# A change to a kernel

A Trainium2 kernel in raw Bass. Each change is traced through the code before it is run; then its result is given, and at the end why.

## The inputs

From the reference program:

~~~python
kernel_name = 'mk_gnn_ffn_d1_gnn_r32_2652e0'
~~~

The reference program's inputs, by name, type and shape:

~~~text
x: float32 [50000, 256]
src: int32 [50000]
dst: int32 [50000]
L0_gnn_W1: float32 [256, 256]
L0_gnn_b1: float32 [256]
L0_gnn_W2: float32 [256, 256]
L0_gnn_b2: float32 [256]
L0_ffn_sW1: float32 [256, 256]
L0_ffn_sb1: float32 [256]
L0_ffn_sW2: float32 [256, 128]
L0_ffn_sb2: float32 [128]
L0_ffn_sW3: float32 [128, 256]
L0_ffn_sb3: float32 [256]
L0_ffn_eW1: float32 [4, 256, 128]
L0_ffn_eb1: float32 [4, 128]
L0_ffn_eW2: float32 [4, 128, 64]
L0_ffn_eb2: float32 [4, 64]
L0_ffn_eW3: float32 [4, 64, 256]
L0_ffn_eb3: float32 [4, 256]
L0_ffn_gW: float32 [256, 4]
L0_ffn_gb: float32 [4]
~~~

## The kernel

This version passes the check below. Parts that the changes do not touch are left out, as marked.

~~~python
from contextlib import ExitStack
import numpy as np
import concourse.bass as bass
from concourse import mybir
F32, F32R, F16, I32 = mybir.dt.float32, mybir.dt.float32r, mybir.dt.float16, mybir.dt.int32
ALU = mybir.AluOpType
ACT = mybir.ActivationFunctionType
AX = mybir.AxisListType
P = 128
N = 50000
E = 50000
D = 256
FT = D // P
GN = 500
NG = N // GN
SP_ = 125
NS = GN // SP_
EQ = 5
CAP = EQ * P
NT = NG * EQ
EP = 125
EC = E // EP
CB = 5
BK = 5
STR = BK * CB
# ... lines 26 to 29 left out
LOW = 32
# ... lines 31 to 33 left out
NX = 4
H1T = 6
H2T = 3
NB3 = 14
# ... lines 38 to 40 left out
RND = 12582912.0
def build(nc, x, src, dst, w1t, w2t, b12, wl1, bl1, wl2, bl2, wl3, b3, gw, gb,
          ident, bases16, upper16, iota16, iota, selg, tie, out, agg_x, cnt_x):
    with ExitStack() as ctx:
        def sem(name):
            return ctx.enter_context(nc.semaphore(name))
        def sb(name, shape, dt, c=ctx):
            return c.enter_context(nc.sbuf_tensor(name, shape, dt))
        bank = [ctx.enter_context(nc.psum_tensor(f"bank{b}", [P, 512], F32)) for b in range(8)]
        ident_sb = sb("ident_sb", [P, P], F32)
        iota_sb = sb("iota_sb", [P, GN], F32)
        bias12 = sb("bias12", [P, NS, D], F32)
        bl1_sb = sb("bl1_sb", [P, H1T], F32)
        bl2_sb = sb("bl2_sb", [P, H2T], F32)
        gb_sb = sb("gb_sb", [P, NX], F32)
        tie_sb = sb("tie_sb", [P, NX, NX], F32)
        half_neg = sb("half_neg", [P, EQ], F32)
        ones_r = sb("ones_r", [P, 8], F32R)
        zeros_r = sb("zeros_r", [P, 8], F32R)
# ... lines 60 to 64 left out
        gw_hl = sb("gw_hl", [P, 2, FT, 8], F32R)
        b3_r = sb("b3_r", [NB3, D], F32R)
        selg_r = sb("selg_r", [NB3, 2, P], F32R)
# ... lines 68 to 70 left out
        s_passed = sem("lone_waits_passed")
        def wait_alone(eng, on, value):
            eng.wait_ge(on, value)
            if not isinstance(value, int):
                eng.sem_inc(s_passed, 1)
        s_w = sem("weights_loaded")
# ... lines 77 to 148 stand in the diff
            ones16 = sb("ones16", [EP, EP + 1], F16, c1)
            zero16 = sb("zero16", [EP, GN], F16, c1)
            ei = sb("ei", [EP, 2, EC], I32, c1)
            ef = sb("ef", [EP, 2, EC], F32, c1)
            t0 = sb("t0", [EP, EC], F32, c1)
            t1 = sb("t1", [EP, EC], F32, c1)
            t2 = sb("t2", [EP, EC], F32, c1)
            grp = sb("grp", [EP, EC], F32, c1)
            grp16 = sb("grp16", [EP, EC], F16, c1)
            src_pat = sb("src_pat", [EP, EC], I32, c1)
            src_val = sb("src_val", [EP, EC], F32, c1)
            col16 = sb("col16", [EP, EC], F16, c1)
            rank = sb("rank", [EP, EC], F32, c1)
            slot16 = sb("slot16", [EP, EC], F16, c1)
            tcol = sb("tcol", [EP, EC], F32, c1)
# ... lines 164 to 172 stand in the diff
            s_c0 = sem("sort_constants_loaded")
            s_oh = sem("group_onehots_ready")
            s_one = sem("ones_ready")
            s_tot = sem("stream_totals_ready")
            s_base = sem("stream_bases_ready")
            s_run = sem("running_prefix_ready")
            s_pre = sem("prefix_in_psum")
            s_prod = sem("prefix_selected")
            s_rank = sem("ranks_ready")
            def dve_steps(dve):
                count = [0]
                def step(ins):
                    ins.then_inc(s_c, 1)
                    count[0] += 1
                    dve.wait_ge(s_c, count[0])
                return step
            with nc.Block() as block:
                @block.sync
                def _(sp):
                    sp.dma_start(ei[:, 0], src).then_inc(s_edge_in, 16)
                    sp.dma_start(ei[:, 1], dst).then_inc(s_edge_in, 16)
# ... lines 194 to 199 stand in the diff
                    dve.memset(ones16[:], 1.0).then_inc(s_one, 1)
                    dve.memset(zero16[:], 0.0).then_inc(s_one, 1)
                    dve.memset(base[:, 0], 0.0).then_inc(s_base, 1)
                    dve.wait_ge(s_edge_in, 32)
                    step(dve.tensor_copy(ef[:], ei[:]))
                    step(dve.tensor_scalar(t0[:], ef[:, 0], 1.0 / GN, -0.499, ALU.mult, ALU.add))
                    step(dve.tensor_scalar(grp[:], t0[:], RND, RND, ALU.add, ALU.subtract))
                    step(dve.tensor_copy(grp16[:], grp[:]))
                    dve.wait_ge(s_c0, 48)
                    for k in range(NIT):
                        a = slice(k * STR, (k + 1) * STR)
                        dve.tensor_tensor(
# ... lines 212 to 217 stand in the diff
                    step(dve.tensor_scalar(t2[:], t0[:], RND, RND, ALU.add, ALU.subtract))
                    step(dve.scalar_tensor_tensor(out=t0[:], in0=t2[:], scalar=-float(NS),
                                                  in1=t1[:], op0=ALU.mult, op1=ALU.add))
                    step(dve.tensor_scalar(t1[:], t0[:], float(SP_), 1.0, ALU.mult, ALU.add))
                    step(dve.tensor_tensor(col16[:], t1[:], t2[:], ALU.add))
                    step(dve.tensor_scalar(t0[:], ef[:, 1], HALF_SRC - 0.5, float(NEG_UP),
                                           ALU.is_gt, ALU.mult))
# ... lines 225 to 229 left out
                    for s_ in range(STR):
                        dve.wait_ge(s_tot, s_ // CB + 1)
                        dve.tensor_tensor(
                            base[:, s_ + 1], base[:, s_],
# ... lines 234 to 242 stand in the diff
                                             scalar=-float(LOW), in1=base[LR:EP + 1, 0:STR],
                                             op0=ALU.mult, op1=ALU.add).then_inc(s_run, BK)
                    dve.nop().then_inc(s_prod, BK)
# ... lines 246 to 257 stand in the diff
                            if b:
                                selected(b - 1)
                        selected(BK - 1)
                    dve.wait_ge(s_rank, NIT * BK)
                    step(dve.tensor_reduce(tmax[:, 0:1], base[0:1, STR], AX.X, ALU.max))
                    step(dve.tensor_scalar(tmax[:, 1:2], tmax[:, 0:1], 1.0 / CAP, 0.4995,
                                           ALU.mult, ALU.add))
                    step(dve.tensor_scalar(tmax[:, 2:3], tmax[:, 1:2], RND, RND, ALU.add,
                                           ALU.subtract))
                    step(dve.tensor_copy(rounds_sb[:], tmax[:, 2:3]))
                @block.tensor
                def _(pe):
# ... lines 270 to 278 left out
                    with pe.Fori(0, NIT - 2) as it:
                        pe.wait_ge(s_oh, it + 2)
# ... lines 281 to 286 left out
                    pe.wait_ge(s_base, STR + 2)
                    with pe.Fori(0, NIT) as it:
                        for b in range(BK):
                            n = it * BK + b
                            at = it * STR + b * CB
                            run = run16[:, b * CB:(b + 1) * CB].rearrange("p c g -> p (c g)")
                            o = bank[b][0:EP + 1, 0:CB * NG]
                            pe.wait_ge(s_prod, n + 1)
                            pe.wait_ge(s_run, n + 1)
# ... lines 296 to 303 stand in the diff
                            act.copy(run16[LR:EP + 1, b * CB:(b + 1) * CB]
                                     .rearrange("p c g -> p (c g)"),
                                     bank[b][LR:EP + 1, 0:CB * NG]).then_inc(s_run, 1)
            c_oh.close()
            rows1 = sb("slot_oh", [EP, UNR, CB, P], F16, c1)
            rowsv = sb("slot_val", [EP, UNR, 2, CB, P], F16, c1)
            cols1 = sb("cols1", [EP, UNR, CB, NT], F16, c1)
            tpat = sb("tpat", [P, NT], I32, c1)
            tsrc = sb("tsrc", [P, NT], F32, c1)
            tneg = sb("tneg", [P, NT], F32, c1)
            rank_r = sb("rank_r", [EP, EC], F32, c1)
            class TableSems:
                def __init__(self, tag, ahead):
                    self.ahead = ahead
                    self.step = sem(tag + "table_step")
                    self.row1 = sem(tag + "slot_onehots_ready")
                    self.rowv = sem(tag + "slot_sources_ready")
                    self.rowc = sem(tag + "slot_columns_ready")
                    self.col = sem(tag + "table_onehots_ready")
                    self.added = sem(tag + "table_chunks_added")
                    self.sums = sem(tag + "table_sums_done")
                    self.out = sem(tag + "table_written")
            NB = NTI * UNR
            def table_vector(dve, T, r, rk):
                steps = [0]
                def step(ins):
                    ins.then_inc(T.step, 1)
                    steps[0] += 1
                    if steps[0] < 7:
                        dve.wait_ge(T.step, r * 7 + steps[0])
                    else:
                        wait_alone(dve, T.step, r * 7 + 7)
# ... lines 336 to 346 left out
                with dve.Fori(0, NTI) as it:
                    for u in range(UNR):
                        at = it * (UNR * CB) + u * CB
                        dve.wait_ge(T.added, r * (NB + UNR) + it * UNR + (u + 1))
# ... lines 351 to 375 left out
            def table_pool(pool, T, r):
                with pool.Fori(0, NTI) as it:
                    for u in range(UNR):
                        at = it * (UNR * CB) + u * CB
                        pool.wait_ge(T.row1, r * NB + it * UNR + (u + 1))
                        pool.tensor_tensor(
                            rowsv[:, u, 1], rows1[:, u],
                            col16[:, bass.ds(at, CB)].unsqueeze(2)
                            .to_broadcast([EP, CB, P]), ALU.mult).then_inc(T.rowc, 1)
            def table_scalar(act, T, r):
                with act.Fori(0, NTI) as it:
                    for u in range(UNR):
                        act.wait_ge(T.row1, r * NB + it * UNR + (u + 1))
# ... lines 389 to 414 left out
            with ExitStack() as cx:
# ... lines 416 to 428 left out
                R = {n: sem("more_" + n) for n in
                     "zeros cleared slots gathered stats rstd vector split sums out added".split()}
                with nc.Block() as block:
                    @block.sync
                    def _(sp):
                        rounds = sp.value_load(rounds_sb[0:1, 0:1], min_val=1, max_val=E // CAP + 1)
                        with sp.If(rounds > 1):
                            sp.wait_ge(R["zeros"], 2)
                            with sp.Fori(0, NG) as g:
                                sp.dma_start(agg_x[bass.ds(g, 1)][0],
                                             r_sum[:].rearrange("p f n -> p (f n)"))\
                                  .then_inc(R["cleared"], 16)
                                sp.dma_start(cnt_x[bass.ds(g, 1)][0], r_cnt[:])\
                                  .then_inc(R["cleared"], 16)
                            sp.wait_ge(R["cleared"], 32 * NG)
                    @block.gpsimd
                    def _(pool):
                        rounds = pool.value_load(rounds_sb[0:1, 0:1], min_val=1,
                                                 max_val=E // CAP + 1)
                        with pool.If(rounds > 1):
                            pool.wait_ge(R["cleared"], 32 * NG)
                            with pool.Fori(0, rounds - 1) as r:
                                table_pool(pool, TX, r)
                                wait_alone(pool, TX.out, r * 9 + 10)
                                with pool.Fori(0, NG) as g:
# ... lines 454 to 472 left out
                                    pool.dma_start(agg_x[bass.ds(g, 1)][0],
                                                   r_sum[:].rearrange("p f n -> p (f n)"),
                                                   accum_op=ALU.add).then_inc(R["added"], 16)
                                    pool.dma_start(cnt_x[bass.ds(g, 1)][0], r_cnt[:],
                                                   accum_op=ALU.add).then_inc(R["added"], 16)
                                    wait_alone(pool, R["added"], n * 32 + 32)
                    @block.vector
                    def _(dve):
                        rounds = dve.value_load(rounds_sb[0:1, 0:1], min_val=1,
                                                max_val=E // CAP + 1)
                        with dve.If(rounds > 1):
                            dve.memset(r_sum[:], 0.0).then_inc(R["zeros"], 1)
                            dve.memset(r_cnt[:], 0.0).then_inc(R["zeros"], 1)
                            dve.memset(r_rows[:], 0.0).then_inc(R["split"], 1)
                            dve.tensor_copy(rank_r[:], rank[:]).then_inc(R["split"], 1)
                            dve.nop().then_inc(TX.out, 1)
                            dve.wait_ge(R["split"], 2)
                            with dve.Fori(0, rounds - 1) as r:
                                dve.tensor_scalar(rank_r[:], rank_r[:], -float(CAP), None,
                                                  ALU.add).then_inc(R["split"], 1)
                                dve.wait_ge(R["split"], r * (NG + 1) + 3)
# ... lines 494 to 497 left out
                                    def step(ins, k=1):
                                        ins.then_inc(R["vector"], 1)
                                        steps[0] += 1
                                        if k:
                                            dve.wait_ge(R["vector"], n * VS + steps[0])
# ... lines 503 to 535 left out
                    def _(pe):
# ... lines 537 to 559 left out
                    def _(act):
                        rounds = act.value_load(rounds_sb[0:1, 0:1], min_val=1,
                                                max_val=E // CAP + 1)
                        with act.If(rounds > 1):
                            with act.Fori(0, rounds - 1) as r:
                                table_scalar(act, TX, r)
            T0 = TableSems("", 0)
            with nc.Block() as block:
                @block.vector
                def _(dve):
                    table_vector(dve, T0, 0, rank)
                @block.gpsimd
                def _(pool):
                    table_pool(pool, T0, 0)
                @block.scalar
                def _(act):
                    table_scalar(act, T0, 0)
                @block.tensor
                def _(pe):
                    table_tensor(pe, T0, 0)
        with ExitStack() as c2:
# ... lines 581 to 612 left out
            e_mv = sb("e_mv", [P, EQ, 2], F32, c2)
# ... lines 614 to 616 left out
            ln = {}
            for k in (1, 2):
                ln[k] = dict(st=sb(f"l{k}_st", [SP_, NS, 6], F32, c2),
                             mv=sb(f"l{k}_mv", [SP_, NS, 2], F32, c2),
# ... lines 621 to 637 left out
            s_more = sem("more_sums_loaded")
            s_agf = sem("all_sums_ready")
            x_v = x.rearrange("(g p s) d -> g p s d", p=SP_, s=NS)
            out_v = out.rearrange("(g p s) d -> g p s d", p=SP_, s=NS)
            s_x = [sem(f"x_loaded{h}") for h in range(2)]
            s_rows = [sem(f"rows_gathered{h}") for h in range(2)]
            s_store = [sem(f"out_stored{h}") for h in range(2)]
# ... lines 645 to 653 left out
            S = {n: sem(n) for n in names}
            class G:
                def __init__(self, k, c):
                    self.k, self.c = k, c
                    self.h = c % 2
                def __add__(self, d):
                    return G(self.k, self.c + d)
                def at(self):
                    return self.k * 2 + self.c
                def n(self, per, done=0):
                    return self.k * (2 * per) + (self.c * per + done)
                def dma(self, per):
                    return self.k * per + (self.c // 2 + 1) * per
            def layernorm_pool(pool, g, k, mv, tag, per):
                n = mv.shape[1]
                pn = mv.shape[0]
                wait_alone(pool, S[f"{tag}_mv_ready"], g.n(per, per))
                L = ln[k] if k else dict(var=e_var, rstd=e_rstd)
                pool.tensor_scalar(L["var"][:], mv[:, :, 1], EPS, None,
                                   ALU.add).then_inc(S[f"{tag}_var_ready"], 1)
                pool.wait_ge(S[f"{tag}_var_ready"], g.n(1, 1))
                if tag == "e":
                    pool.wait_ge(S["e_norm_ready"], g.n(EQ))
                elif tag == "l1":
                    pool.wait_ge(S["xn_ready"], g.n(NS))
                else:
                    pool.wait_ge(S["x1n_ready"], g.n(NS))
                pool.tensor_tensor(L["rstd"][:], L["var"][:], half_neg[0:pn, 0:n],
                                   ALU.pow).then_inc(S[f"{tag}_rstd_ready"], 1)
            def gather(pool, g):
                pool.wait_ge(S["e_lo_ready"], g.n(1, -1)) if g.c >= 2 else None
                if g.c >= 2:
                    pool.wait_ge(s_rows[g.h], (g + -2).dma(16 * EQ))
                pool.tensor_copy(slots[g.h][:], src_of_slot[:, bass.ds(g.at() * EQ, EQ)])\
                    .then_inc(S["slots_copied"], 1)
                wait_alone(pool, S["slots_copied"], g.n(1, 1))
                for q in range(EQ):
                    pool.indirect_dma_start(
                        out=rows[g.h][:, q, :], out_offset=None, in_=x,
                        in_offset=bass.IndirectOffsetOnAxis(ap=slots[g.h][:, q:q + 1], axis=0),
                        bounds_check=N - 1, oob_is_err=False).then_inc(s_rows[g.h], 16)
            def edges_vector_a(dve, g):
                dve.wait_ge(s_rows[g.h], g.dma(16 * EQ))
                dve.wait_ge(S["e_var_ready"], g.n(1)) if g.c else None
                for q in range(EQ):
                    dve.bn_stats(e_st[:, q, :], rows[g.h][:, q, :]).then_inc(S["e_st_ready"], 1)
                wait_alone(dve, S["e_st_ready"], g.n(EQ, EQ))
                for q in range(EQ):
                    dve.bn_aggr(e_mv[:, q, :], e_st[:, q, :]).then_inc(S["e_mv_ready"], 1)
            def edges_vector_nb(dve, g):
                dve.wait_ge(S["e_rstd_ready"], g.n(1, 1))
# ... lines 705 to 711 stand in the diff
                    .then_inc(S["cols_copied"], 1)
                if g.c:
                    wait_alone(pool, S["agg_done"], g.n(3))
                wait_alone(pool, S["cols_copied"], g.n(1, 1))
# ... lines 716 to 722 stand in the diff
                                   ALU.add).then_inc(S["oh_sum_ready"], 1)
                pool.wait_ge(S["oh_sum_ready"], g.n(3, 1))
                pool.tensor_tensor(oh_four[:], oh_pair[:, 0], oh_pair[:, 1],
                                   ALU.add).then_inc(S["oh_sum_ready"], 1)
                pool.wait_ge(S["oh_sum_ready"], g.n(3, 2))
                if g.c:
                    pool.wait_ge(S["agg_done"], g.n(3))
                pool.tensor_tensor(oh_sum[:], e_oh[:, 4].bitcast(F32), oh_four[:],
                                   ALU.add).then_inc(S["oh_sum_ready"], 1)
            def edges_vector_lo(dve, g):
                dve.wait_ge(S["e_hi_ready"], g.n(1, 1))
                dve.tensor_tensor(e_lo[:], rows[g.h][:], e_hi[:].bitcast(F32),
                                  ALU.subtract).then_inc(S["e_lo_ready"], 1)
# ... lines 736 to 741 left out
            def edges_scalar_hi(act, g):
# ... lines 743 to 745 left out
                act.copy(e_hi[:], rows[g.h][:]).then_inc(S["e_hi_ready"], 1)
# ... lines 747 to 759 left out
            def ln1_vector_a(dve, g):
                dve.wait_ge(s_x[g.h], g.dma(16))
                if g.c:
                    dve.wait_ge(S["l1_var_ready"], g.n(1))
                for s in range(NS):
                    dve.bn_stats(ln[1]["st"][:, s, :], x_sb[g.h][:, s, :])\
                       .then_inc(S["l1_st_ready"], 1)
                wait_alone(dve, S["l1_st_ready"], g.n(NS, NS))
                for s in range(NS):
                    dve.bn_aggr(ln[1]["mv"][:, s, :], ln[1]["st"][:, s, :])\
                       .then_inc(S["l1_mv_ready"], 1)
            def ln1_vector_nb(dve, g):
                dve.wait_ge(S["l1_rstd_ready"], g.n(1, 1))
                dve.scalar_tensor_tensor(out=ln[1]["nb"][:], in0=ln[1]["mv"][:, :, 0], scalar=-1.0,
                                         in1=ln[1]["rstd"][:], op0=ALU.mult,
                                         op1=ALU.mult).then_inc(S["l1_nb_ready"], 1)
            def ln1_scalar(act, g):
                act.wait_ge(S["l1_nb_ready"], g.n(1, 1))
                act.wait_ge(S["xT_done"], g.n(2)) if g.c else None
                for s in range(NS):
                    act.activation(xn_sb[:, s, :], x_sb[g.h][:, s, :], ACT.Identity,
                                   bias=ln[1]["nb"][:, s:s + 1],
                                   scale=ln[1]["rstd"][:, s:s + 1]).then_inc(S["xn_ready"], 1)
# ... lines 783 to 788 left out
            def to_hi(act, dst, g, f, b, done, ready):
                act.wait_ge(S[done], g.n(2 if done != "agg_done" else 3, f + 1))
                act.copy(dst[:, f, :], bank[b][:, 0:GN]).then_inc(S[ready], 1)
            def to_lo(dve, dst, hi, g, f, b, hi_ready, ready):
                dve.wait_ge(S[hi_ready], g.n(2, f + 1))
                dve.tensor_tensor(dst[:, f, :], bank[b][:, 0:GN], hi[:, f, :].bitcast(F32),
                                  ALU.subtract).then_inc(S[ready], 1)
# ... lines 796 to 918 left out
            def step_scalar(act, i, more, front, back, prep):
                g, p = i + 1, i + 2
                def ag_high(f):
                    if f == 0 and g.c:
                        act.wait_ge(S["gnn_done"], g.n(2))
                    if more:
                        act.wait_ge(s_agf, g.n(FT, f + 1))
                        act.copy(ag_hi[:, f, :], agf_sb[:, f, :]).then_inc(S["agg_hi_ready"], 1)
# ... lines 927 to 935 left out
                if back:
                    act.wait_ge(S["lg_done"], i.n(1, 1))
                    act.copy(lgT_sb[:], bank[7][0:8, 0:GN]).then_inc(S["lgT_ready"], 1)
# ... lines 939 to 941 left out
                def h1_value(t):
# ... lines 943 to 947 left out
                    act.activation(h1f[t % NF1][:], bank[L1_BANKS[t]][:, 0:GN], ACT.Relu,
                                   bias=bl1_sb[:, t:t + 1]).then_inc(S["h1_relu_ready"], 1)
                def h1_high(t):
# ... lines 951 to 953 left out
                    act.copy(h1_hi[:, t, :], h1f[t % NF1][:]).then_inc(S["h1_hi_ready"], 1)
                if back:
# ... lines 956 to 967 left out
                    act.copy(wT_r[:], bank[6][0:NB3, 0:GN]).then_inc(S["wT_ready"], 1)
                if prep:
                    edges_scalar_norm(act, p)
                if back:
                    def h2_value(t):
# ... lines 973 to 975 left out
                        act.activation(h2f[t][:], bank[t % 2][:, 0:GN], ACT.Relu,
                                       bias=bl2_sb[:, t:t + 1]).then_inc(S["h2_relu_ready"], 1)
                    def h2_high(t):
# ... lines 979 to 984 left out
                        act.copy(h2_hi[:, t, :], h2f[t][:]).then_inc(S["h2_hi_ready"], 1)
# ... lines 986 to 994 left out
            def gates_vector(dve, i):
                own = [0]
                NGS = 13
                def step(ins):
                    ins.then_inc(S["gates_own"], 1)
                    own[0] += 1
                    dve.wait_ge(S["gates_own"], i.n(NGS, own[0]))
# ... lines 1002 to 1010 left out
                dve.tensor_tensor(z[:], z[:], g1[:].unsqueeze(2).to_broadcast(b4),
                                  ALU.subtract).then_inc(S["gate_step"], 1)
# ... lines 1013 to 1017 left out
                dve.tensor_tensor(gd[:], ga[:], r, ALU.subtract).then_inc(S["gate_step"], 1)
# ... lines 1019 to 1035 left out
                dve.tensor_tensor(wst[:, :, NX:2 * NX], gd[:], wst[:, :, 0:NX],
                                  ALU.subtract).then_inc(S["gates_ready"], 1)
                assert own[0] + 1 == NGS
            def graph_vector(dve, g, j):
# ... lines 1040 to 1045 left out
                for s in (2 * j, 2 * j + 1):
                    dve.scalar_tensor_tensor(
# ... lines 1048 to 1050 left out
                        op0=ALU.mult, op1=ALU.add).then_inc(S["x1_ready"], 1)
# ... lines 1052 to 1057 left out
            def step_vector(dve, i, more, front, back, prep):
                g, p = i + 1, i + 2
                def ag_low(f):
                    if more:
                        dve.wait_ge(S["agg_hi_ready"], g.n(2, f + 1))
                        dve.tensor_tensor(ag_lo[:, f, :], agf_sb[:, f, :],
                                          ag_hi[:, f, :].bitcast(F32),
                                          ALU.subtract).then_inc(S["agg_lo_ready"], 1)
                    else:
                        to_lo(dve, ag_lo, ag_hi, g, f, 4 + f, "agg_hi_ready", "agg_lo_ready")
                def add_more(f):
                    dve.wait_ge(s_more, g.n(32, 32))
# ... lines 1070 to 1077 stand in the diff
                    ag_low(0)
# ... lines 1079 to 1084 stand in the diff
                        dve.wait_ge(S["agg_done"], g.n(3, 3))
                        dve.tensor_tensor(cnt_sb[:], bank[6][0:SP_, 0:NS], more_cnt[:],
                                          ALU.add).then_inc(S["cnt_ready"], 1)
                    ag_low(1)
                    for f in range(FT):
# ... lines 1090 to 1097 left out
                def h1_low(t):
                    dve.wait_ge(S["h1_hi_ready"], i.n(H1T, t + 1))
                    dve.tensor_tensor(h1_lo[:, t, :], h1f[t % NF1][:],
                                      h1_hi[:, t, :].bitcast(F32),
                                      ALU.subtract).then_inc(S["h1_lo_ready"], 1)
                if back:
# ... lines 1104 to 1109 stand in the diff
                if prep:
                    ln1_vector_a(dve, p)
                if front:
# ... lines 1113 to 1120 stand in the diff
                    dve.tensor_tensor(h2f[t][:], h2f[t][:], bank[6 + t][:, 0:GN],
                                      ALU.mult).then_inc(S["h2_gated"], 1)
                def h2_low(t):
                    dve.wait_ge(S["h2_hi_ready"], i.n(H2T, t + 1))
                    dve.tensor_tensor(h2_lo[:, t, :], h2f[t][:], h2_hi[:, t, :].bitcast(F32),
                                      ALU.subtract).then_inc(S["h2_lo_ready"], 1)
                if back:
                    gated(0)
                if front:
                    if g.c:
                        dve.wait_ge(S["l2_var_ready"], g.n(1))
                    graph_stats(dve, g, 0)
                if back:
# ... lines 1134 to 1139 stand in the diff
                    graph_stats(dve, g, 1)
                    for s in range(NS):
                        wait_alone(dve, S["l2_st_ready"], g.n(NS, s + 1))
                        dve.bn_aggr(L["mv"][:, s, :], L["st"][:, s, :])\
# ... lines 1144 to 1149 stand in the diff
                        dve.wait_ge(S["x1T_done"], g.n(2))
                    for s in range(NS):
                        dve.tensor_scalar(x1n_sb[:, s, :], x1_sb[g.h][:, s, :],
                                          L["mv"][:, s, 0:1], L["rstd"][:, s:s + 1],
                                          ALU.subtract, ALU.mult).then_inc(S["x1n_ready"], 1)
                if back:
# ... lines 1156 to 1170 left out
            def load_more(sp, g):
                if g.c:
                    sp.wait_ge(s_agf, g.n(FT))
# ... lines 1174 to 1180 left out
            def step_sync(sp, i, more, back, load):
                if load:
                    load_x(sp, i + 3)
                if more and (not isinstance(i.k, int) or i.c + 2 < NG):
                    load_more(sp, i + 2)
                if back:
                    sp.wait_ge(S["out_ready"], i.n(2, 2))
# ... lines 1188 to 1204 stand in the diff
                run(eng, G(0, 1))
                run(eng, G(0, 2))
                with eng.Fori(0, (NG - 6) // 2) as k:
                    run(eng, G(k, 3))
                    run(eng, G(k, 4))
                for c in range(NG - 3, NG):
                    run(eng, G(0, c))
# ... lines 1212 to 1222 left out
            with nc.Block() as block:
                @block.sync
                def _(sp):
                    def program(more):
                        load_x(sp, G(0, 0))
                        load_x(sp, G(0, 1))
                        if more:
                            load_more(sp, G(0, 0))
                        def run(e, i):
                            f = flags(i)
                            step_sync(e, i, more, f["back"], f["load"])
                        steps(run, sp)
                        for h in range(2):
                            sp.wait_ge(s_store[h], 16 * (NG // 2))
# ... lines 1237 to 1249 stand in the diff
                        step_pool(e, i, f["front"], f["prep"], f["load"])
                    steps(run, pool)
                @block.vector
                def _(dve):
                    for h in range(2):
                        dve.memset(rows[h][:], 0.0).then_inc(S["rows_cleared"], 1)
                    dve.memset(wst[:], 1.0).then_inc(S["rows_cleared"], 1)
                    dve.memset(one16[:], 1.0).then_inc(S["rows_cleared"], 1)
# ... lines 1258 to 1267 stand in the diff
                            step_vector(e, i, more, f["front"], f["back"], f["prep"])
                        steps(run, dve)
                    either(dve, program)
                @block.scalar
                def _(act):
                    def program(more):
                        edges_scalar_norm(act, G(0, 0))
                        edges_scalar_hi(act, G(0, 0))
                        ln1_scalar(act, G(0, 0))
                        def run(e, i):
                            f = flags(i)
                            step_scalar(e, i, more, f["front"], f["back"], f["prep"])
                        steps(run, act)
                    either(act, program)
                @block.tensor
                def _(pe):
                    pe.wait_ge(S["rows_cleared"], 4)
                    def run(e, i):
                        f = flags(i)
                        step_tensor(e, i, f["front"], f["back"])
                    steps(run, pe)
def _rows(a):
    return np.ascontiguousarray(a)
def kernel(**inputs):
# ... lines 1292 to 1301 left out
    l2 = np.stack([np.concatenate([e2[e], half] if e % 2 == 0 else [half, e2[e]], axis=1)
# ... lines 1303 to 1306 left out
    b3 = np.concatenate([v[f + "eb3"]] * 3 + [v[f + "sb3"][None]] * 2, axis=0)
    selg = np.zeros((NB3, 3, P), np.float32)
# ... lines 1309 to 1314 left out
    tie = np.zeros((P, NX, NX), np.float32)
# ... lines 1316 to 1320 left out
    named = {
# ... lines 1322 to 1325 left out
        "gw": tiles(v[f + "gW"]), "gb": v[f + "gb"],
# ... lines 1327 to 1330 left out
        "iota": np.tile(np.arange(1, GN + 1), (P, 1)).astype(np.float32),
# ... lines 1332 to 1345 left out
~~~

## The check

Each version is built for the chip and then run in the instruction-level simulator with its race detector on. The run must end, and the outputs must be finite and agree with the reference within bounds. A version can fail by a data race, a semaphore race, a deadlock, NaN or inf, wrong values, a read of memory that it has not written, or a refusal by the build. The simulator fills memory that was never written with NaN and refuses most reads of bytes that still belong to an earlier tile.

## Change 1, to the kernel above

~~~diff
--- before.py
+++ after.py
@@ -77,72 +77,22 @@
         s_cst = sem("constants_loaded")
         s_edge_in = sem("edges_loaded")
         s_bs = sem("bias_ready")
-        with ExitStack() as c0:
+        with ExitStack() as c1:
             stage = {}
             parts = (("w1", w1t, w1_hl, 1), ("w2", w2t, w2_hl, 1), ("wl1", wl1, wl1_hl, 1),
                      ("wl2", wl2, wl2_hl, 1), ("wl3", wl3, wl3_hl, 1))
             for nm, ap, hl, _ in parts:
-                stage[nm] = sb("st_" + nm, [P, *hl.shape[2:]], F32, c0)
-            st_gw = sb("st_gw", [P, FT, NX], F32, c0)
-            st_b3 = sb("st_b3", [NB3, D], F32, c0)
-            st_b3b = sb("st_b3b", [NB3, D], F32, c0)
-            st_sel = sb("st_sel", [NB3, 3, P], F32, c0)
-            st_b = sb("st_b", [P, 2, D], F32, c0)
-            b3_hi = sb("b3_hi", [NB3, D], F32R, c0)
-            b3_lo = sb("b3_lo", [NB3, D], F32, c0)
+                stage[nm] = sb("st_" + nm, [P, *hl.shape[2:]], F32, c1)
+            st_gw = sb("st_gw", [P, FT, NX], F32, c1)
+            st_b3 = sb("st_b3", [NB3, D], F32, c1)
+            st_b3b = sb("st_b3b", [NB3, D], F32, c1)
+            st_sel = sb("st_sel", [NB3, 3, P], F32, c1)
+            st_b = sb("st_b", [P, 2, D], F32, c1)
+            b3_hi = sb("b3_hi", [NB3, D], F32R, c1)
+            b3_lo = sb("b3_lo", [NB3, D], F32, c1)
             s_hi = sem("weight_high_ready")
+            s_small = sem("small_weight_step")
             s_lo = sem("weight_low_ready")
-            with nc.Block() as block:
-                @block.sync
-                def _(sp):
-                    for nm, ap, _, _ in parts:
-                        sp.dma_start(stage[nm][:], ap).then_inc(s_w, 16)
-                    sp.dma_start(st_gw[:], gw).then_inc(s_w, 16)
-                    sp.dma_start(st_b3[:], b3).then_inc(s_w, 16)
-                    sp.dma_start(st_sel[:], selg).then_inc(s_w, 16)
-                    sp.dma_start(st_b[:], b12.partition_broadcast(P)).then_inc(s_w, 16)
-                    sp.dma_start(ident_sb[:], ident).then_inc(s_cst, 16)
-                    sp.dma_start(iota_sb[:], iota).then_inc(s_cst, 16)
-                    sp.dma_start(bl1_sb[:], bl1).then_inc(s_cst, 16)
-                    sp.dma_start(bl2_sb[:], bl2).then_inc(s_cst, 16)
-                    sp.dma_start(gb_sb[:], gb.partition_broadcast(P)).then_inc(s_cst, 16)
-                    sp.dma_start(tie_sb[:], tie).then_inc(s_cst, 16)
-                @block.vector
-                def _(dve):
-                    dve.wait_ge(s_w, 16 * 9)
-                    n = 0
-                    for nm, _, hl, _ in parts:
-                        dve.tensor_copy(hl[:, 0], stage[nm][:]).then_inc(s_hi, 1)
-                        n += 1
-                        dve.wait_ge(s_hi, n)
-                        dve.tensor_tensor(hl[:, 1], stage[nm][:], hl[:, 0].bitcast(F32),
-                                          ALU.subtract).then_inc(s_lo, 1)
-                    dve.tensor_copy(gw_hl[:, 0, :, 0:NX], st_gw[:]).then_inc(s_hi, 1)
-                    dve.tensor_copy(gw_hl[:, 1, :, 0:NX], st_gw[:]).then_inc(s_hi, 1)
-                    dve.memset(gw_hl[:, 1, :, NX:8].bitcast(F32), 0.0).then_inc(s_lo, 1)
-                    dve.wait_ge(s_hi, n + 2)
-                    dve.tensor_tensor(gw_hl[:, 0, :, NX:8], st_gw[:],
-                                      gw_hl[:, 0, :, 0:NX].bitcast(F32),
-                                      ALU.subtract).then_inc(s_lo, 1)
-                    dve.tensor_copy(b3_hi[:], st_b3[:]).then_inc(s_hi, 1)
-                    dve.wait_ge(s_hi, n + 3)
-                    dve.tensor_tensor(b3_lo[:], st_b3[:], b3_hi[:].bitcast(F32),
-                                      ALU.subtract).then_inc(s_hi, 1)
-                    dve.wait_ge(s_hi, n + 4)
-                    dve.tensor_scalar(st_b3b[:], b3_lo[:], st_sel[:, 2, 1:2], None,
-                                      ALU.mult).then_inc(s_hi, 1)
-                    dve.wait_ge(s_hi, n + 5)
-                    dve.scalar_tensor_tensor(out=b3_r[:], in0=b3_hi[:].bitcast(F32),
-                                             scalar=st_sel[:, 2, 0:1], in1=st_b3b[:],
-                                             op0=ALU.mult, op1=ALU.add).then_inc(s_lo, 1)
-                    dve.tensor_copy(selg_r[:], st_sel[:, 0:2]).then_inc(s_lo, 1)
-                    for s in range(NS):
-                        dve.tensor_tensor(bias12[:, s], st_b[:, 0], st_b[:, 1],
-                                          ALU.add).then_inc(s_bs, 1)
-                    dve.memset(half_neg[:], -0.5).then_inc(s_bs, 1)
-                    dve.memset(ones_r[:].bitcast(F32), 1.0).then_inc(s_bs, 1)
-                    dve.memset(zeros_r[:].bitcast(F32), 0.0).then_inc(s_bs, 1)
-        with ExitStack() as c1:
             up16 = sb("up16", [EP, EP + 1], F16, c1)
             base16 = sb("base16", [EP + 1, EP + 1], F16, c1)
             io16 = sb("io16", [P, GN], F16, c1)
@@ -164,9 +114,8 @@
             tmax = sb("tmax", [1, 4], F32, c1)
             c_oh = ExitStack()
             oh = sb("oh", [EP, EC, NG], F16, c_oh)
-            prod = sb("prod", [EP, BK, CB, NG], F32, c_oh)
+            prod = sb("prod", [EP + 1, BK, CB, NG], F32, c_oh)
             base = sb("base", [EP + 1, STR + 1, NG], F32, c_oh)
-            base_t = sb("base_t", [EP + 1, STR, NG], F32, c_oh)
             base_hi = sb("base_hi", [EP + 1, STR, NG], F16, c_oh)
             run16 = sb("run16", [EP + 1, STR, NG], F16, c_oh)
             s_c = sem("sort_step")
@@ -194,6 +143,18 @@
                     sp.dma_start(io16[:], iota16).then_inc(s_c0, 16)
                     sp.dma_start(up16[:], upper16).then_inc(s_c0, 16)
                     sp.dma_start(base16[:], bases16).then_inc(s_c0, 16)
+                    for nm, ap, _, _ in parts:
+                        sp.dma_start(stage[nm][:], ap).then_inc(s_w, 16)
+                    sp.dma_start(st_gw[:], gw).then_inc(s_w, 16)
+                    sp.dma_start(st_b3[:], b3).then_inc(s_w, 16)
+                    sp.dma_start(st_sel[:], selg).then_inc(s_w, 16)
+                    sp.dma_start(st_b[:], b12.partition_broadcast(P)).then_inc(s_w, 16)
+                    sp.dma_start(ident_sb[:], ident).then_inc(s_cst, 16)
+                    sp.dma_start(iota_sb[:], iota).then_inc(s_cst, 16)
+                    sp.dma_start(bl1_sb[:], bl1).then_inc(s_cst, 16)
+                    sp.dma_start(bl2_sb[:], bl2).then_inc(s_cst, 16)
+                    sp.dma_start(gb_sb[:], gb.partition_broadcast(P)).then_inc(s_cst, 16)
+                    sp.dma_start(tie_sb[:], tie).then_inc(s_cst, 16)
                 @block.vector
                 def _(dve):
                     step = dve_steps(dve)
@@ -212,6 +173,29 @@
                             oh[:, a], grp16[:, a].unsqueeze(2).to_broadcast([EP, STR, NG]),
                             io16[0:EP, 0:NG].unsqueeze(1).to_broadcast([EP, STR, NG]),
                             ALU.is_equal).then_inc(s_oh, 1)
+                    dve.wait_ge(s_w, 16 * 9)
+                    dve.tensor_copy(gw_hl[:, 0, :, 0:NX], st_gw[:]).then_inc(s_small, 1)
+                    dve.tensor_copy(gw_hl[:, 1, :, 0:NX], st_gw[:]).then_inc(s_small, 1)
+                    dve.memset(gw_hl[:, 1, :, NX:8].bitcast(F32), 0.0).then_inc(s_lo, 1)
+                    dve.wait_ge(s_small, 2)
+                    dve.tensor_tensor(gw_hl[:, 0, :, NX:8], st_gw[:],
+                                      gw_hl[:, 0, :, 0:NX].bitcast(F32),
+                                      ALU.subtract).then_inc(s_lo, 1)
+                    dve.tensor_copy(b3_hi[:], st_b3[:]).then_inc(s_small, 1)
+                    dve.wait_ge(s_small, 3)
+                    dve.tensor_tensor(b3_lo[:], st_b3[:], b3_hi[:].bitcast(F32),
+                                      ALU.subtract).then_inc(s_small, 1)
+                    dve.wait_ge(s_small, 4)
+                    dve.tensor_scalar(st_b3b[:], b3_lo[:], st_sel[:, 2, 1:2], None,
+                                      ALU.mult).then_inc(s_small, 1)
+                    dve.wait_ge(s_small, 5)
+                    dve.scalar_tensor_tensor(out=b3_r[:], in0=b3_hi[:].bitcast(F32),
+                                             scalar=st_sel[:, 2, 0:1], in1=st_b3b[:],
+                                             op0=ALU.mult, op1=ALU.add).then_inc(s_lo, 1)
+                    dve.tensor_copy(selg_r[:], st_sel[:, 0:2]).then_inc(s_lo, 1)
+                    dve.memset(half_neg[:], -0.5).then_inc(s_bs, 1)
+                    dve.memset(ones_r[:].bitcast(F32), 1.0).then_inc(s_bs, 1)
+                    dve.memset(zeros_r[:].bitcast(F32), 0.0).then_inc(s_bs, 1)
                     step(dve.scalar_tensor_tensor(out=t1[:], in0=grp[:], scalar=-float(GN),
                                                   in1=ef[:, 0], op0=ALU.mult, op1=ALU.add))
                     step(dve.tensor_scalar(t0[:], t1[:], 1.0 / NS, -0.375, ALU.mult, ALU.add))
@@ -234,9 +218,10 @@
                             bank[s_ // CB][0:EP + 1, (s_ % CB) * NG:(s_ % CB + 1) * NG],
                             ALU.add).then_inc(s_base, 1)
                         dve.wait_ge(s_base, s_ + 2)
-                    step(dve.tensor_scalar(base_t[:], base[:, 0:STR], 1.0 / LOW, -0.49,
+                    base_t = prod[:].rearrange("p b c g -> p (b c) g")
+                    step(dve.tensor_scalar(base_t, base[:, 0:STR], 1.0 / LOW, -0.49,
                                            ALU.mult, ALU.add))
-                    step(dve.tensor_scalar(base_hi[:], base_t[:], RND, RND, ALU.add,
+                    step(dve.tensor_scalar(base_hi[:], base_t, RND, RND, ALU.add,
                                            ALU.subtract))
                     dve.tensor_copy(run16[0:LR], base_hi[0:LR]).then_inc(s_base, 1)
                     dve.scalar_tensor_tensor(out=run16[LR:EP + 1], in0=base_hi[LR:EP + 1],
@@ -246,12 +231,12 @@
                     with dve.Fori(0, NIT) as it:
                         def selected(b):
                             dve.wait_ge(s_prod, it * BK + (BK + b + 1))
-                            dve.tensor_reduce(rank[:, bass.ds(it * STR + b * CB, CB)], prod[:, b],
+                            dve.tensor_reduce(rank[:, bass.ds(it * STR + b * CB, CB)], prod[0:EP, b],
                                               AX.X, ALU.add).then_inc(s_rank, 1)
                         for b in range(BK):
                             dve.wait_ge(s_run, it * BK + (BK + b + 1))
                             dve.tensor_tensor(
-                                prod[:, b],
+                                prod[0:EP, b],
                                 bank[b][0:EP, 0:CB * NG].rearrange("p (c g) -> p c g", c=CB),
                                 oh[:, bass.ds(it * STR + b * CB, CB)], ALU.mult)\
                                .then_inc(s_prod, 1)
@@ -296,8 +281,21 @@
                             pe.matmul(o, base16[:], run, start=True, stop=False)
                             pe.matmul(o, up16[:], onehots(at), start=False,
                                       stop=True).then_inc(s_pre, 1)
+                @block.gpsimd
+                def _(pool):
+                    for n, (nm, _, hl, _) in enumerate(parts):
+                        pool.wait_ge(s_hi, n + 1)
+                        pool.tensor_tensor(hl[:, 1], stage[nm][:], hl[:, 0].bitcast(F32),
+                                           ALU.subtract).then_inc(s_lo, 1)
+                    pool.wait_ge(s_w, 16 * 9)
+                    for s in range(NS):
+                        pool.tensor_tensor(bias12[:, s], st_b[:, 0], st_b[:, 1],
+                                           ALU.add).then_inc(s_bs, 1)
                 @block.scalar
                 def _(act):
+                    act.wait_ge(s_w, 16 * 9)
+                    for nm, _, hl, _ in parts:
+                        act.copy(hl[:, 0], stage[nm][:]).then_inc(s_hi, 1)
                     with act.Fori(0, NIT) as it:
                         for b in range(BK):
                             act.wait_ge(s_pre, it * BK + (b + 1))
@@ -705,7 +703,7 @@
                 dve.scalar_tensor_tensor(out=e_nb[:], in0=e_mv[:, :, 0], scalar=-1.0,
                                          in1=e_rstd[:], op0=ALU.mult,
                                          op1=ALU.mult).then_inc(S["e_nb_ready"], 1)
-            def edges_pool_oh(pool, g):
+            def edges_onehots(pool, g):
                 if g.c:
                     pool.wait_ge(S["e_oh_ready"], g.n(EQ))
                 pool.tensor_copy(cols[:], col_of_slot[:, bass.ds(g.at() * EQ, EQ)])\
@@ -716,7 +714,7 @@
                 for q in range(EQ):
                     pool.tensor_scalar(e_oh[:, q, :], iota_sb[:], cols[:, q:q + 1], None,
                                        ALU.is_equal).then_inc(S["e_oh_ready"], 1)
-            def edges_pool_sum(pool, g):
+            def edges_sum(pool, g):
                 pool.wait_ge(S["e_oh_ready"], g.n(EQ, EQ))
                 pool.tensor_tensor(oh_pair[:], e_oh[:, 0:2].bitcast(F32),
                                    e_oh[:, 2:4].bitcast(F32),
@@ -1070,8 +1068,6 @@
                     dve.wait_ge(S["agg_done"], g.n(3, f + 1))
                     dve.tensor_tensor(agf_sb[:, f, :], bank[4 + f][:, 0:GN],
                                       more_sb[:, f, :], ALU.add).then_inc(s_agf, 1)
-                if prep:
-                    edges_vector_a(dve, p)
                 if front:
                     if more:
                         add_more(0)
@@ -1079,6 +1075,8 @@
                 if back:
                     for f in range(FT):
                         to_lo(dve, x1T_lo, x1T_hi, i, f, f, "x1T_hi_ready", "x1T_lo_ready")
+                if prep:
+                    edges_vector_a(dve, p)
                 if front:
                     if more:
                         add_more(1)
@@ -1104,6 +1102,8 @@
                     gates_vector(dve, i)
                 if prep:
                     edges_vector_nb(dve, p)
+                if not back:
+                    edges_onehots(dve, p)
                 if back:
                     for t in range(H1T):
                         h1_low(t)
@@ -1113,8 +1113,6 @@
                     dve.wait_ge(S["xb_ready"], g.n(1, 1))
                     dve.wait_ge(S["inv_ready"], g.n(1, 1))
                     graph_vector(dve, g, 0)
-                if prep:
-                    ln1_vector_nb(dve, p)
                 def gated(t):
                     dve.wait_ge(S["gate_bc_done"], i.n(2, t + 1))
                     dve.wait_ge(S["h2_relu_ready"], i.n(H2T, t + 1))
@@ -1134,6 +1132,8 @@
                     gated(1)
                     for t in range(H2T):
                         h2_low(t)
+                if prep:
+                    ln1_vector_nb(dve, p)
                 if front:
                     L = ln[2]
                     graph_vector(dve, g, 1)
@@ -1144,6 +1144,8 @@
                            .then_inc(S["l2_mv_ready"], 1)
                 if prep:
                     edges_vector_lo(dve, p)
+                if not back:
+                    edges_sum(dve, p)
                 if front:
                     dve.wait_ge(S["l2_rstd_ready"], g.n(1, 1))
                     if g.c:
@@ -1188,17 +1190,18 @@
                     sp.dma_start(out_v[bass.ds(i.at(), 1)][0] if not isinstance(i.k, int)
                                  else out_v[i.at()], out_sb[i.h][:]).then_inc(s_store[i.h], 16)
             def step_pool(pool, i, front, prep, load):
-                if prep:
-                    layernorm_pool(pool, i + 2, 0, e_mv, "e", EQ)
-                    edges_pool_oh(pool, i + 2)
                 if load:
                     gather(pool, i + 3)
                 if prep:
+                    layernorm_pool(pool, i + 2, 0, e_mv, "e", EQ)
+                    if i.c >= 0:
+                        edges_onehots(pool, i + 2)
+                        edges_sum(pool, i + 2)
                     layernorm_pool(pool, i + 2, 1, ln[1]["mv"], "l1", NS)
-                    edges_pool_sum(pool, i + 2)
+                if front:
+                    layernorm_pool(pool, i + 1, 2, ln[2]["mv"], "l2", NS)
+                if prep:
                     xb_pool(pool, i + 2)
-                if front:
-                    layernorm_pool(pool, i + 1, 2, ln[2]["mv"], "l2", NS)
             def steps(run, eng):
                 run(eng, G(0, -1))
                 run(eng, G(0, 0))
@@ -1237,13 +1240,12 @@
                     either(sp, program)
                 @block.gpsimd
                 def _(pool):
+                    pool.wait_ge(S["rows_cleared"], 1)
+                    gather(pool, G(0, 0))
                     pool.wait_ge(S["rows_cleared"], 2)
-                    gather(pool, G(0, 0))
                     gather(pool, G(0, 1))
                     layernorm_pool(pool, G(0, 0), 0, e_mv, "e", EQ)
                     layernorm_pool(pool, G(0, 0), 1, ln[1]["mv"], "l1", NS)
-                    edges_pool_oh(pool, G(0, 0))
-                    edges_pool_sum(pool, G(0, 0))
                     xb_pool(pool, G(0, 0))
                     def run(e, i):
                         f = flags(i)
@@ -1258,10 +1260,12 @@
                     dve.wait_ge(S["rows_cleared"], 4)
                     def program(more):
                         p = G(0, 0)
+                        ln1_vector_a(dve, p)
+                        edges_onehots(dve, p)
                         edges_vector_a(dve, p)
-                        ln1_vector_a(dve, p)
                         edges_vector_nb(dve, p)
                         ln1_vector_nb(dve, p)
+                        edges_sum(dve, p)
                         edges_vector_lo(dve, p)
                         def run(e, i):
                             f = flags(i)
~~~

### Trace

1. Hunks in order.
- a. The weight block and `c0` go. The staging tiles join `c1`; `s_small` is new.
- b. `prod` grows to `EP + 1` partitions; the tile `base_t` goes.
- c. SP issues the 9 `s_w` and 6 `s_cst` DMAs in the sort block.
- d. DVE does the gw, b3, selg and memset work there, on `s_small`, `s_lo`, `s_bs`.
- e. `base_t` becomes a view of `prod`; the loop uses `prod[0:EP, b]`.
- f. Pool writes `hl[:, 1]` and `bias12`; ACT writes `hl[:, 0]` and increments `s_hi`.
- g. `edges_pool_oh` and `edges_pool_sum` are renamed.
- h. `step_vector`: `edges_vector_a` and `ln1_vector_nb` move later; onehots and sum run on DVE `if not back`.
- i. `step_pool` is reordered: gather first, l2 before `xb_pool`.
- j. The prologues: the `rows_cleared` wait is split; group 0 onehots and sum move to DVE.

2. Space. `oh` is 400·100·2 = 80,000 B, `prod` 10,000, `base` 10,400, `base_hi` and `run16` 5,000 each. The staging tiles now live beside these, and `base_t` returns 10,000 B. The `hl` shapes are left out, so no total can be formed. The growth is a real risk of refusal and stays unquantified.

3. Weights. Every reader waits `s_w >= 144`, the full count of nine DMAs, itself or through ACT. Pool reads `stage[nm]` after `s_hi >= n + 1`, which ACT raises after its own `s_w` wait. `s_hi` now has one producer, ACT. `s_small` counts: two gw copies give 2, `b3_hi` 3, `b3_lo` 4, `st_b3b` 5. These match the waits 2, 3, 4, 5. `s_lo` and `s_bs` get increments from two engines; no printed line waits on them. Pool's operands are all SBUF. ACT already writes a high half by `act.copy(e_hi[:], ...)`, and Pool's fp32 subtraction leaves the remainder of whatever ACT stored. Whether the builder accepts a Pool output into `hl[:, 1]` depends on its dtype, which is left out; the Trainium skill does not say.

4. The removed block carried no wait on `s_cst`, and its end separated the weight work from later phases. The sort block's end now does so. The readers of `ident_sb`, `iota_sb`, `tie_sb` sit two blocks later. A printed wait on `s_cst` does not appear in either version; new reader `dve` of `iota_sb` comes far later, but the closing line is left out.

5. `base_t` on `prod`. The view is [126, 25, 100], equal to `base[:, 0:STR]`. It is written by a `step`, read by the next `step` into `base_hi`, and each `step` waits on `s_c`. The first write `prod[0:EP, 0]` follows both waits on the same engine. The loop rewrites partitions 0 to 124 before `selected(b)` reads them, after `s_prod >= BK + b + 1`. Closed by the second `step`.

6. Prologue, `rows_cleared`. Increments 1 and 2 come from the memsets of `rows[0]` and `rows[1]` on one engine whose queue is strict FIFO, each increment attached to its memset. Gather 0 at count 1 writes `rows[0]` only. This holds.

7. Who makes which onehots? `flags` is left out. Reading `back` as false only at `i.c = -1`: DVE makes group 0 (prologue) and group 1 (step −1); Pool makes groups 2 onward under `i.c >= 0` and `prep`. Were `back` false elsewhere, a group would be made twice. With the stated reading each group is made once, so `cols_copied`, `e_oh_ready`, `oh_sum_ready` keep their counts.

8. Group 1 on DVE: `e_oh_ready >= 5`, copy of `cols`, `agg_done >= 3`, `cols_copied >= 2`. Can `agg_done >= 3` be met at step −1? The `front` code before it already waits for the aggregate of group 0 (`g.n(3, 3)` in the `more` path), and PE needs only group 0's `e_oh`, `oh_sum`, `e_hi`, `e_lo`, all made in the prologues. No cycle. `edges_sum` for group 1 waits `e_oh_ready >= 10`, then `oh_sum_ready` 4 and 5.

9. The handover to Pool at step 0, group 2. Pool waits `e_oh_ready >= 10`, copies `cols`, waits `agg_done >= 6`, then overwrites `e_oh`. Does that follow DVE's reads of `e_oh` in `edges_sum` for group 1? The third `agg_done` increment of a group is the count in `bank[6]`, and `edges_sum` guards `oh_sum` with `agg_done >= g.n(3)`, so PE reads `oh_sum` for it. `agg_done = 6` therefore implies `oh_sum` of group 1 was written, after all three adds. The PE line is left out; the guard supports the reading. `oh_pair`, `oh_four` and the `oh_sum_ready` counts 7, 8 follow the same wait, so no two engines' increments interleave.

10. Deadlock at step 0? Pool order: gather 3, e-norm 2, onehots 2, l1 of 2, l2 of 1, xb 2.
- Gather 3 waits `e_lo_ready >= g.n(1, -1) = 2`, from DVE step −1. DVE reaches `edges_vector_lo(1)` after `ln1_vector_nb(1)`, needing Pool's l1 of group 1 in step −1. Then it waits `l2_rstd_ready >= 1`, which Pool gives at step −1 after `l2_mv_ready >= 4`, produced earlier on DVE.
- Pool step −1 begins with gather 2: `e_lo_ready >= 1` from the DVE prologue, `s_rows[0] >= 80`. Both come without Pool.
- `agg_done >= 6` needs PE's step 0 front, whose inputs are step −1 products. DVE's `edges_vector_nb(2)` needs only e-norm 2, ahead of that wait.
- Pool's l1 waits `l1_mv_ready` from `ln1_vector_a(p)`, which precedes the moved `ln1_vector_nb(p)`; l2 waits `l2_mv_ready`, which follows it. The orders agree.
A middle step, `G(k, 3)`, repeats this pattern with register values. In the last steps `prep` and `load` drop out, leaving l2 alone.

11. `xb_pool(p)` now follows l2 of `g`, so `xb` of p is written after `graph_vector(g, 1)`; it is needed at the next step's `xb_ready` wait. `xb_pool` is left out. ACT's `ln1_scalar(p)` now gets `l1_nb_ready` after `h2_low`; its place in `step_scalar` is left out. If it preceded the h2 work there would be a cycle; the printed order shows h2 work right after `edges_scalar_norm`, with only lines 986 to 994 following, and `edges_scalar_norm` needs only `e_nb_ready`.

12. Gather p+1 ahead of e-norm p: it writes `rows[h]` of group p−1, guarded by `e_lo_ready`, which follows `e_hi_ready`. The moved `edges_vector_a(p)` keeps its waits `s_rows` and `e_var_ready`. `slots[h]` is guarded by the `s_rows` wait.

13. Weighing. No printed line yields a certain fault. Ranked possibilities: a build refusal for SBUF space (step 2) would be met first; then a race at the DVE-to-Pool handover of `e_oh` (step 9); then a cycle through unseen ACT lines (step 11). The riskiest new access is Pool's overwrite of `e_oh` for group 2, closed by `wait_alone(pool, S["agg_done"], g.n(3))`. The forecast is a pass, with moderate confidence.

Verdict before the run: it passes the check (chance of passing: 62 in 100).

### Result

The version failed with a data race.

~~~text
RaceCondition: Single-core race (core 0)
READ(iota_sb) without proper synchronization with prior op WRITE(iota_sb) that updates constants_loaded to 32, but this READ only waited on constants_loaded >= 0. The prior op is SDMA packets on HWDGE queue of SP (qSPDynamicHW) engines 0,1,2,3,4,5,6,7,8,9,10,11,12,13,14,15 (#15 on engine 0).
Prior Instruction I-67 :  SP DMACopy out=[dt.float32@iota_sb_set:[[500, 128], [1, 500]]] in=[dt.float32@in_iota_set:[[500, 128], [1, 500]]] queue=qSPDynamicHW mode=Copy oob_is_err=True cce_op=AluOpType.bypass single_packet=False ant_dge_precooked=True  update:S[constants_loaded]+=16
Current Instruction I-2810 : DVE TensorScalarPtr wait:S[cols_copied]>=1 out=[dt.float32r@e_oh_set:[[2500, 128], [1, 500]]] in=[dt.float32@iota_sb_set:[[500, 128], [1, 500]], dt.float32@cols_set:[[5, 128], [1, 1]]] op0=AluOpType.is_equal reverse0=False op1=AluOpType.bypass reverse1=False apply_transpose=False is_tensor_scalar_addr=False is_scalar_tensor_tensor=False is_tensor_tensor_scan=False negate_second_output=False  update:S[e_oh_ready]++1
~~~

## Trying a fix

The message says that I-2810, the DVE `is_equal` in `edges_onehots`, reads `iota_sb` with no wait on `constants_loaded`. The prior write is the second of SP's six `s_cst` DMAs, which brings the count to 32. The change made DVE the reader in the prologue and queued these DMAs last in the sort block. There DVE waits for `s_edge_in`, `s_c0` and `s_w`, none of which counts them. A block's end joins engines, not SP's pending DMAs. A repair by a wait on `s_cst` has to supply the full count, 6 * 16 = 96, because DMAs sharing a semaphore may finish out of order. Waiting on DVE inside the sort block also puts the later readers of `bl1_sb`, `bl2_sb` and Pool's `iota_sb`, and likely those of `ident_sb`, `gb_sb` and `tie_sb`, behind that block's end.

~~~diff
--- before.py
+++ after.py
@@ -175,4 +175,5 @@
                             ALU.is_equal).then_inc(s_oh, 1)
                     dve.wait_ge(s_w, 16 * 9)
+                    dve.wait_ge(s_cst, 16 * 6)
                     dve.tensor_copy(gw_hl[:, 0, :, 0:NX], st_gw[:]).then_inc(s_small, 1)
                     dve.tensor_copy(gw_hl[:, 1, :, 0:NX], st_gw[:]).then_inc(s_small, 1)
~~~

DVE itself observes all six DMAs before the block ends, so its prologue read is ordered, and the block's end carries that to Pool, ACT and PE. SP issues the DMAs without waiting for DVE, so the wait adds no cycle. No tile or increment is added and the space total stays. The remaining risk is a second fault behind this one, such as the `e_oh` handover from DVE to Pool or an order in left-out ACT lines. A pass is likely. Chance of passing: 82 in 100.

The patched version passed the check.

The run confirms that DVE's wait for 96 removes the race; the patched version was not run on a chip. The patch cures the fault and keeps the whole change. It gives up the overlap of the six constant DMAs with DVE's remaining sort work, since the first reported reader comes later. A wait before `edges_onehots(dve, p)` would also order that read. Cover for other engines through the block's end was not tested alone.

## Why change 1 failed

The Trainium skill, "DMA: Bandwidth & Descriptors", states that a DMA's increment lands after every earlier write of the same SDMA engine. Before the change the constants were issued ahead of the 128-partition `io16` load, whose 16 engines' increments DVE awaited; that likely covered them. The later `s_x` load does not: by `x_v` it has 125 rows, so it runs on 5 engines, though the body of `load_x` is left out. No printed wait therefore guarantees the order on a chip; the blocks between make stale data look unlikely (not run).

The trace in hindsight. Step 4 met the place and let it go. It noted that "A printed wait on `s_cst` does not appear in either version", then relied on "The sort block's end now does so" and on a closing line "left out". It never asked what had covered `iota_sb` before, though the diff showed the constant DMAs going from ahead of an awaited load to the tail of SP's list.

The diff also moved group 0's read from Pool, where the `e_mv_ready` wait put it behind DVE's `s_rows` wait on the gathers, to DVE ahead of that wait. Step 4 saw the new reader but called it "far later" instead of asking which waits it had lost. Step 13 did not rank this risk at all.

"Two blocks later" is also a miscount: the block with the reported read is the third printed after the sort block. Step 10's "Both come without Pool" is wrong as well: Pool's own `gather` raises `s_rows`, and DVE's prologue needs Pool's `e_rstd_ready` before it raises `e_lo_ready`. Pool issues both in its prologue, before step −1, so no cycle follows.

The risks that step 13 ranked (SBUF space, the `e_oh` handover, a cycle through ACT) stand unchanged in the patched version, and the check raised none of them.

To carry over. When DMAs move later in an engine's issue order, find for each destination the full-count wait that precedes its first read. If its semaphore is never waited on, check whether an awaited later DMA in the same issue order, over every engine that the unawaited one used, had been covering it and still does.
